# A change to a kernel

A Trainium2 kernel in raw Bass. Each change is traced through the code before it is run; then its result is given, and at the end why.

## The inputs

From the reference program:

~~~python
kernel_name = 'mk_xattn_ffn_d1_seqx_r4_57d4df'
~~~

The reference program's inputs, by name, type and shape:

~~~text
x: float32 [16, 112, 256]
ctx_1024: float32 [16, 375, 256]
mask_BxS2_ik0: int32 [16, 375]
L0_xattn_Wq: float32 [256, 256]
L0_xattn_bq: float32 [256]
L0_xattn_Wk: float32 [256, 256]
L0_xattn_bk: float32 [256]
L0_xattn_Wv: float32 [256, 256]
L0_xattn_bv: float32 [256]
L0_xattn_Wo: float32 [256, 256]
L0_xattn_bo: float32 [256]
L0_ffn_router_w: float32 [256, 8]
L0_ffn_w1: float32 [8, 256, 512]
L0_ffn_w2: float32 [8, 512, 256]
~~~

## The kernel

This version passes the check below. Parts that the changes do not touch are left out, as marked.

~~~python
from contextlib import ExitStack
import concourse.bass as bass
from concourse import mybir
F32 = mybir.dt.float32
F32R = mybir.dt.float32r
I32 = mybir.dt.int32
U8 = mybir.dt.uint8
ALU = mybir.AluOpType
ACT = mybir.ActivationFunctionType
AX = mybir.AxisListType
P = 128
B, S, D = 16, 112, 256
C = 375
CP = C + 1
H, DK = 16, 16
E, F = 8, 512
KD = D // P
# ... lines 18 to 21 left out
QUADS = H // 4
T = B * S
NT = T // P
GB = 4
NG = B // GB
SG = GB * S
TG = 2 * P
NTG = T // TG
TOP = 2
STEPS = T * TOP // TG + E - 1
# ... lines 32 to 40 left out
RINGS = 3
VC = 32
MAGIC = 0x5f3759df
BK_ST, BK_MAX, BK_KV, BK_OUT = 0, 3, 5, 7
# ... lines 45 to 55 stand in the diff
def ctx_home(n):
    return n if n < 2 else (0, 2, 1)[(n - 2) % 3]
def tiles_of(u):
# ... lines 59 to 64 stand in the diff
        self.par, self.turn, self.n = off % 2, i + off // 2, 2 * i + off
        self.ring, self.lap = off % RINGS, off // RINGS
    def after(self, k):
        return Batch(self.i, self.off + k)
def xattn_moe_kernel(nc, x_rows, x_tiles, ctx_t, mask, wq_t, wk_t, wv_t, wo_t, bq, bk, bv, bo,
                     router_w, w1, w2, out):
    ctx = ExitStack()
    with ctx:
        def sem(name):
            return ctx.enter_context(nc.semaphore(name))
        base = (nc.sbuf_base + 63) // 64 * 64
        cursor = {"at": base, "top": base}
        def sb(name, shape, dt=F32):
            size = 1 if dt == U8 else 4
            for n in shape[1:]:
                size *= n
            off = cursor["at"]
            cursor["at"] += (size + 63) // 64 * 64
            cursor["top"] = max(cursor["top"], cursor["at"])
            return nc.alloc_sbuf_tensor_at(name, shape, dt, offset=off)
# ... lines 85 to 90 left out
        wh = sb("attn_w_hi", [P, 4, KD, D], F32R)
# ... lines 92 to 99 stand in the diff
        bv_c = sb("bv_c", [P, KD])
# ... lines 101 to 104 left out
        pos = sb("gate_pos", [P, NT, E])
# ... lines 106 to 114 left out
        place_no = numbers[:, place_at]
        slot_no = numbers[:, slot_at].rearrange("p (c n) -> p c n", c=TOP)
        expert_reach, block_less_lane, lane_past = numbers[:, reach_at], numbers[:, block_at], numbers[:, past_at]
# ... lines 118 to 130 left out
        x2 = sb("x2", [P, NT, D])
# ... lines 132 to 136 left out
        placed = sb("placed", [P, TOP, NT, ER], F32R)
# ... lines 138 to 162 left out
        xr_at = cursor["at"]
# ... lines 164 to 186 left out
        step_no = sb("step_no", [1, STEPS, E])
# ... lines 188 to 191 left out
        xn2 = [sb(f"xn2_{p}", [P, 2, D]) for p in range(RINGS)]
# ... lines 193 to 198 left out
        y_back = sb("y_back", [P, NT, TOP, D])
        assert cursor["at"] <= weights_end, "the outputs come back where the experts' raw weights were"
        cursor["at"] = weights_end
# ... lines 202 to 207 stand in the diff
        ones = sb("ones", [P, P], F32R)
        earlier = sb("earlier", [P, P], F32R)
# ... lines 210 to 214 left out
        mo2 = sb("moments2", [P, NT, 2])
        block_start = sb("block_start", [P, E, T // TG])
        rows_below = sb("rows_below", [P, E, E])
        is_block = sb("is_block", [P, E, T // TG])
# ... lines 219 to 229 left out
        fh = [sb(f"flat_t_hi{p}", [P, KD, TG], F32R) for p in range(2)]
        fl = [sb(f"flat_t_lo{p}", [P, KD, TG], F32R) for p in range(2)]
        gates = [sb(f"gate{n}", [P, NT, E]) for n in range(7)]
        chosen = sb("chosen_experts", [P, TOP, NT, E])
        of_chosen = sb("of_chosen", [P, TOP, NT, E])
        both = sb("both_experts", [P, NT, E], F32R)
# ... lines 236 to 241 left out
        lane_of = sb("lane_of", [P, TOP, NT])
        in_block = sb("in_block", [P, TOP, NT])
        weight = sb("weight", [P, TOP, NT])
        row_var, row_rstd, minus_half = (sb(n, [P, NT]) for n in ("row_var", "row_rstd", "minus_half"))
# ... lines 246 to 254 left out
        ps = ctx.enter_context(nc.psum_tensor("ps", [P, 8, 512], F32))
# ... lines 256 to 265 left out
        q_written = [sem(f"q_written{p}") for p in range(2)]
# ... lines 267 to 270 left out
        wh_ready, wl_ready, rw_ready = (sem(n) for n in (
# ... lines 272 to 282 left out
        st_done, pf_ready, pv_done = (sem(n) for n in (
# ... lines 284 to 286 left out
        th_ready, tl_ready = (sem(n) for n in (
            "th_ready", "tl_ready"))
        stats_ready, mom_ready, std_ready, rstd_ready, xn_ready = (sem(n) for n in (
            "stats_ready", "mom_ready", "std_ready", "rstd_ready", "xn_ready"))
        xt_done, xh_ready, xl_ready = (sem(n) for n in (
            "xt_done", "xh_ready", "xl_ready"))
        qproj_done, qf_ready, qh_ready, ql_ready = (sem(n) for n in (
            "qproj_done", "qf_ready", "qh_ready", "ql_ready"))
        xb_ready, oproj_done, resid_added, chain_step = (sem(n) for n in (
            "xb_ready", "oproj_done", "resid_added", "chain_step"))
        power_set, row_var_ready, row_rstd_ready, early_xn_ready, late_xn_ready = (sem(n) for n in (
            "power_set", "row_var_ready", "row_rstd_ready", "early_xn_ready", "late_xn_ready"))
        ft_done, fh_ready, fl_ready, logits_done = (sem(n) for n in (
            "ft_done", "fh_ready", "fl_ready", "logits_done"))
        logits_read, shifted_ready, gate_exp = (sem(n) for n in (
            "logits_read", "shifted_ready", "gate_exp"))
        h_done, hf_ready, hh_ready, hl_ready, w1h_ready, w1l_ready, w2h_ready, w2l_ready = (sem(n) for n in (
            "h_done", "hf_ready", "hh_ready", "hl_ready", "w1h_ready", "w1l_ready", "w2h_ready", "w2l_ready"))
        consts_set, tri_set, both_ready, ranked, table_ready = (sem(n) for n in (
# ... lines 306 to 314 stand in the diff
        y_done, y_copied, first_added, out_ready, out_written = (sem(n) for n in (
            "y_done", "y_copied", "first_added", "out_ready", "out_written"))
        y_scattered = [sem(f"y_scattered{p}") for p in range(2)]
        y_in = [sem(f"y_in{g}") for g in range(NTG)]
        rows_in = [sem(f"rows_in{p}") for p in range(RINGS)]
        w1_in, w2_in = (sem(n) for n in ("w1_in", "w2_in"))
# ... lines 321 to 323 left out
        def has(b):
            return not isinstance(b.n, int) or 0 <= b.n < B
# ... lines 326 to 328 left out
        def _(sp):
# ... lines 330 to 423 left out
            for p in range(2):
                sp.wait_ge(q_written[p], 96 * NG // 2)
            for b in range(B):
                if b == 10:
                    sp.wait_ge(qproj_done, 2 * NG)
                    sp.dma_start(x2[:, :, :], x_tiles.rearrange("n p d -> p n d")).then_inc(x2_in, 16)
# ... lines 430 to 432 left out
            def write_rows(u):
                if u < 6:
                    sp.wait_ge(early_xn_ready, u + 1)
                else:
# ... lines 437 to 443 stand in the diff
            sp.dma_start(w1_all[:, :, :].rearrange("p e (k n) -> p (e k) n", k=KD),
# ... lines 445 to 452 left out
            for p in range(2):
                sp.wait_ge(y_scattered[p], 32 * ((STEPS - p + 1) // 2))
            for g in range(NTG):
                sp.dma_start(y_back[:, 2 * g:2 * g + 2, :, :],
                             y_rows[TOP + TOP * TG * g:TOP + TOP * TG * (g + 1), :]
                             .rearrange("(n p c) d -> p n c d", p=P, c=TOP)).then_inc(y_in[g], 16)
            sp.wait_ge(out_written, 16 * NTG)
        @block.gpsimd
        def _(pool):
# ... lines 462 to 476 left out
            def key_low(b):
                pool.wait_ge(kh_ready, b.n + 1)
                if not early(b, 1):
                    before = b.after(-1)
# ... lines 481 to 503 left out
            def fill(numbers):
                for n in numbers:
                    what, value = fills[n]
                    pool.memset(what.bitcast(F32), value).then_inc(filled, 1)
                    pool.wait_ge(filled, n + 1)
# ... lines 509 to 541 left out
            def constants():
                pool.wait_ge(kf_ready, 2 * B)
                pool.memset(minus_half[:, :], -0.5).then_inc(power_set, 1)
                pool.memset(ones[:, :].bitcast(F32), 1.0)
                pool.memset(zero_row[:, :], 0.0).then_inc(tri_set, 1)
                pool.wait_ge(tri_set, 1)
# ... lines 548 to 583 stand in the diff
                    pool.wait_ge(x2_in, 16)
                    pool.wait_ge(vo_bias_in, 16)
# ... lines 586 to 607 stand in the diff
                    pool.wait_ge(rt_done, t.n - RINGS + 1)
# ... lines 609 to 625 left out
        def _(act):
# ... lines 627 to 659 left out
            def attn_high(b):
                act.wait_ge(at_done, b.n + 1)
                for k in range(KD):
                    act.activation(th[:, k, S * b.n:S * (b.n + 1)], ps[:, BK_AT, S * k:S * (k + 1)], ACT.Identity,
                                   bias=bv_c[:, k:k + 1]).then_inc(th_ready, 1)
# ... lines 665 to 669 left out
            def out_copy(b):
                act.wait_ge(pv_done, QUADS * (b.n + 1))
                if not early(b, 1):
                    act.wait_ge(ott_done, b.n)
                act.copy(ot[:, :], ps[:, BK_OUT, 0:QUADS * S]).then_inc(ot_ready, 1)
# ... lines 675 to 692 left out
            second = first.after(1)
# ... lines 694 to 715 left out
            q_high(3)
# ... lines 717 to 723 stand in the diff
                    key_high(b.after(2))
                if has(b.after(3)):
# ... lines 726 to 742 left out
            def flat_high(u):
                act.wait_ge(ft_done, u + 1)
                if u >= 2:
                    act.wait_ge(logits_done, u - 1)
                n = P * UNITS[u][1]
                act.copy(fh[u % 2][:, :, 0:n], ps[:, BK_FLAT[u % 2], 0:KD * n].rearrange("p (k n) -> p k n", k=KD))\
# ... lines 749 to 771 stand in the diff
                    act.wait_ge(h_done, t.n - 1)
                act.copy(fh[t.par][:, :, :], ps[:, BK_T + t.par, :].rearrange("p (k n) -> p k n", k=KD))\
# ... lines 774 to 783 left out
            def silu(t):
# ... lines 785 to 788 left out
                src = ps[:, 2 * t.par:2 * t.par + 2, :].rearrange("p a (b n) -> p (a b) n", b=2)
                act.activation(hf[t.par][:, :, :], src, ACT.Silu).then_inc(hf_ready, 1)
# ... lines 791 to 804 left out
            def step(t):
                if is_step(t.after(1)):
                    w1_high(t.after(1))
                    rows_high(t.after(1))
                if is_step(t):
                    silu(t)
# ... lines 811 to 817 stand in the diff
                step(Batch(0, n))
# ... lines 819 to 823 left out
        def _(dve):
# ... lines 825 to 828 left out
            def keys(b, t):
# ... lines 830 to 834 left out
                dve.scalar_tensor_tensor(out=kf[:, t, :], in0=ps[:, BK_KV + t, 0:CP], scalar=bk_c[:, t:t + 1],
                                         in1=keep[:, b.n, :], op0=ALU.add, op1=ALU.mult).then_inc(kf_ready, 1)
            def attn_low(b):
                dve.wait_ge(th_ready, KD * (b.n + 1))
                for k in range(KD):
                    col = slice(S * b.n, S * (b.n + 1))
                    dve.scalar_tensor_tensor(out=tl[:, k, col], in0=ps[:, BK_AT, S * k:S * (k + 1)],
                                             scalar=bv_c[:, k:k + 1], in1=th[:, k, col].bitcast(F32),
                                             op0=ALU.add, op1=ALU.subtract).then_inc(tl_ready, 1)
# ... lines 844 to 859 left out
            def normalise(b):
                dve.wait_ge(ott_done, b.n + 1)
                o = ps[0:S, BK_KV + 1, :].rearrange("p (q a d) -> p q a d", q=HALF, a=2)
                r = rsum[:, :].rearrange("p (q a) -> p q a", a=2)
                dve.reciprocal(r, o[:, :, :, DK]).then_inc(rsum_ready, 1)
                dve.wait_ge(rsum_ready, b.n + 1)
                if not early(b, 1):
                    dve.wait_ge(at_done, b.n)
                dve.tensor_tensor(ah[:, :].rearrange("p (a q d) -> p q a d", a=2, q=HALF), o[:, :, :, 0:DK],
                                  rsum[:, :].rearrange("p (q a b) -> p q a b", a=2, b=1)
                                  .to_broadcast([S, HALF, 2, DK]), ALU.mult).then_inc(an_ready, 1)
# ... lines 871 to 901 left out
            second, third = first.after(1), first.after(2)
# ... lines 903 to 929 left out
            keys(third, 0)
# ... lines 931 to 937 stand in the diff
                n_steps[0] += 1
                ins.then_inc(chain_step, 1)
                dve.wait_ge(chain_step, n_steps[0])
            def residual(u):
                tiles = tiles_of(u)
                dve.wait_ge(oproj_done, u + 1)
                dve.wait_ge(xb_ready, tiles.start // 2 + 1)
                dve.tensor_tensor(x2[:, tiles, :],
                                  ps[:, BK_PROJ[u], 0:D * UNITS[u][1]].rearrange("p (n d) -> p n d", d=D),
                                  x2[:, tiles, :], ALU.add).then_inc(resid_added, 1)
            def row_stats(u):
                dve.wait_ge(resid_added, u + 1)
# ... lines 950 to 965 stand in the diff
                    normalise(before)
                if has(after):
                    maxima(after, range(11, 14))
# ... lines 969 to 974 stand in the diff
                if has(b.after(3)):
# ... lines 976 to 980 left out
                if has(before):
                    attn_low(before)
# ... lines 983 to 992 stand in the diff
                n = P * UNITS[u][1]
                dve.tensor_tensor(fl[u % 2][:, :, 0:n],
                                  ps[:, BK_FLAT[u % 2], 0:KD * n].rearrange("p (k n) -> p k n", k=KD),
# ... lines 996 to 1026 stand in the diff
                dve.wait_ge(both_ready, 1)
                step(dve.tensor_reduce(early_sum[:, :], both[:, 0:EARLY_NT, :].bitcast(F32).rearrange("p n e -> p e n"),
                                       AX.X, ALU.add))
                dve.tensor_copy(both_early[:, :], early_sum[:, :]).then_inc(both_ready, 1)
# ... lines 1031 to 1060 stand in the diff
            def blocks_of_lanes():
                dve.wait_ge(sel_set, 1)
                step(dve.tensor_scalar(lane_table[:, :], blocks[:, :], float(TG // P), -float(REACH), ALU.mult, ALU.add))
# ... lines 1064 to 1067 left out
            def read_lanes():
                dve.wait_ge(lanes_filled, 1)
                dve.tensor_copy(lane_tokens[0:ER, :], ps[0:ER, BK_PLACED, 0:P]).then_inc(lanes_read, 1)
            def list_tokens():
# ... lines 1072 to 1076 left out
                dve.tensor_tensor(slot_i[:, :], ps[:, BK_TOKEN, 0:NB], spare[:, :], ALU.add).then_inc(slots_ready, 1)
# ... lines 1078 to 1105 left out
            def w1_low(t):
# ... lines 1107 to 1110 left out
                dve.tensor_tensor(w1l[t.par][:, :, :], w1_all[:, bass.ds(experts[t.n], 1), :]
                                  .rearrange("p a (k n) -> p (a k) n", k=KD), w1h[t.par][:, :, :].bitcast(F32),
                                  ALU.subtract).then_inc(w1l_ready, 1)
            def w2_low(t):
                dve.wait_ge(w2h_ready, t.n + 1)
                dve.tensor_tensor(w2l[t.par][:, :, :], w2_all[:, bass.ds(experts[t.n], 1), :]
                                  .rearrange("p a (k n) -> p (a k) n", k=KF), w2h[t.par][:, :, :].bitcast(F32),
                                  ALU.subtract).then_inc(w2l_ready, 1)
            def h_low(t):
                dve.wait_ge(hh_ready, t.n + 1)
                dve.tensor_tensor(hl[t.par][:, :, :], hf[t.par][:, :, :], hh[t.par][:, :, :].bitcast(F32),
                                  ALU.subtract).then_inc(hl_ready, 1)
            def expert_step(t):
# ... lines 1124 to 1126 left out
                    rows_low(after)
# ... lines 1128 to 1187 stand in the diff
            list_tokens()
            plan_steps()
            for n in range(-1, STEPS + 1):
# ... lines 1191 to 1203 left out
        def _(pe):
            def product(o, terms, first=True, final=True):
                for n, (lhs, rhs) in enumerate(terms):
                    last = pe.matmul(o, lhs, rhs, start=first and n == 0, stop=final and n == len(terms) - 1)
                return last
# ... lines 1209 to 1264 left out
            def quad_scores(b, j):
                if j == 0:
                    pe.wait_ge(mx_stacked[b.ring], 32 * (b.lap + 1))
                if not (early(b, 1) and j < 1):
                    pe.wait_ge(pf_ready, QUADS * b.n + j)
                for k3 in range(KT):
                    for q in range(2):
                        last = pe.matmul(ps[0:CT, BK_ST + k3, 2 * S * q:2 * S * (q + 1)],
                                         ks[b.ring][0:ROWS, 2 * j + q, k3 * CT:(k3 + 1) * CT],
                                         qs[b.ring][0:ROWS, 2 * j + q, :], start=True, stop=True)
                last.then_inc(st_done, 1)
            def quad_outputs(b, j):
# ... lines 1277 to 1287 left out
            def out_transpose(b):
                pe.wait_ge(ot_ready, b.n + 1)
                if has(b.after(2)):
                    pe.wait_ge(vx_ready, 2 * b.n + 5)
                else:
                    pe.wait_ge(resid_added, 4 if has(b.after(1)) else 6)
                for j in range(QUADS):
                    last = pe.transpose(ps[0:S, BK_KV + 1, P * j:P * (j + 1)], ot[:, S * j:S * (j + 1)], ident[:, :])
                last.then_inc(ott_done, 1)
            def attn_transpose(b):
                pe.wait_ge(an_ready, b.n + 1)
                if has(b.after(2)):
# ... lines 1300 to 1305 stand in the diff
            def project_output(u):
# ... lines 1307 to 1312 left out
                elif u in (1, 3):
                    pe.wait_ge(an_ready, B - 3 + u // 2)
                elif u == 4:
# ... lines 1316 to 1322 stand in the diff
                    last = product(ps[:, BK_PROJ[u], D * a:D * (a + 1)],
# ... lines 1324 to 1326 left out
            def flat_transpose(u):
# ... lines 1328 to 1333 left out
                elif u == 1:
                    pe.wait_ge(resid_added, 5)
                else:
                    pe.wait_ge(logits_read, u - 1)
                n = UNITS[u][1]
# ... lines 1339 to 1354 stand in the diff
                def heads(*numbers):
                    if has(after):
# ... lines 1357 to 1449 left out
            pe.wait_ge(qf_ready, KD * NG)
            for b in range(B - 1):
                turn(Batch(0, b))
            def rank_early():
                pe.wait_ge(tri_set, 2)
                pe.wait_ge(both_ready, 1)
# ... lines 1456 to 1461 stand in the diff
                                     stop=n == EARLY_NT - 2)
                last.then_inc(ranked, 1)
            def rank_late():
                pe.wait_ge(both_ready, 3)
                late = NT - EARLY_NT
# ... lines 1467 to 1486 stand in the diff
                pe.wait_ge(lane_blocks_ready, 1)
                pe.matmul(ps[:, BK_TOKEN, 0:NB], lane_tokens[0:ER, :], block_of_lane[0:ER, :], start=True, stop=True)\
# ... lines 1489 to 1520 left out
            def step(t):
                if is_step(t):
                    hidden(t)
                if is_step(t.after(1)):
                    rows_transpose(t.after(1))
# ... lines 1526 to 1569 stand in the diff
def kernel(x, ctx_1024, mask_BxS2_ik0, L0_xattn_Wq, L0_xattn_bq, L0_xattn_Wk, L0_xattn_bk, L0_xattn_Wv,
# ... lines 1571 to 1606 left out
~~~

## The check

Each version is built for the chip and then run in the instruction-level simulator with its race detector on. The run must end, and the outputs must be finite and agree with the reference within bounds. A version can fail by a data race, a semaphore race, a deadlock, NaN or inf, wrong values, a read of memory that it has not written, or a refusal by the build. The simulator fills memory that was never written with NaN and refuses most reads of bytes that still belong to an earlier tile. The race detector takes semaphore waits and drains, with what follows from them, as order. Queue order serves between TensorE's matmuls and transposes, except in the row-tile case below; on another engine it does not order a compute instruction's write after an earlier compute instruction's read, whatever the distance. It also counts as data races, when nothing orders them, two engines on one PSUM bank and 32-partition quadrant, reads included; two matmuls from different row tiles of one tiling mode into one bank and quadrant; and two Pool instructions in which different Q7 cores both read or both write the same 16 partitions, the cores being counted from each operand's start partition. A wait on an engine's compute instruction covers its earlier compute instructions. Most reads of SBUF or PSUM bytes last written under another tensor's name are refused, padding included.

## Change 1, to the kernel above

~~~diff
--- before.py
+++ after.py
@@ -45,11 +45,12 @@
 BK_AT = BK_MAX + 1
 BK_T, BK_Y = 6, 4
 UNITS = ((0, 2), (2, 2), (4, 2), (6, 2), (8, 2), (10, 2), (12, 1), (13, 1))
-GROUPS = ((0, 4), (4, 2), (6, 1), (7, 1))
-BK_PROJ = (5, 6, 5, 6, 5, 6, 0, 1)
+XN_RINGS = 6
+BK_PROJ = (5, 6, 5, 6, 5, 6, 4, 0)
 BK_FLAT = (3, 5)
-BK_RANK, BK_LATE, BK_PLACED, BK_TOKEN = 2, 0, 1, 3
-EARLY_NT = 12
+BK_RANK, BK_LATE, BK_PLACED, BK_TOKEN = 2, 1, 7, 6
+EARLY_NT = 10
+POOL_LANES = (11, 2)
 REACH = T // P
 ER = E * REACH
 N_FILLS = 8
@@ -59,6 +60,9 @@
     return slice(UNITS[u][0], UNITS[u][0] + UNITS[u][1])
 def last_batch(u):
     return (P * tiles_of(u).stop - 1) // S
+def lanes_of(part):
+    tiles = (range(EARLY_NT), range(EARLY_NT, NT))[part]
+    return [(c, n) for c in range(TOP) for n in tiles]
 class Batch:
     def __init__(self, i, off):
         self.i, self.off = i, off
@@ -92,8 +96,8 @@
         wl = sb("attn_w_lo", [P, 4, KD, D], F32R)
         expert_odd_end = cursor["at"]
         rw_raw = sb("router_raw", [P, KD, E])
-        rwh = sb("router_hi", [P, KD, E], F32R)
-        rwl = sb("router_lo", [P, KD, E], F32R)
+        rw = sb("router_parts", [P, KD, 2 * E], F32R)
+        reach = sb("reach", [1, E], F32R)
         bo_b = sb("bo_b", [P, D])
         bq_c = sb("bq_c", [P, KD])
         bk_c = sb("bk_c", [P, KD])
@@ -202,6 +206,8 @@
         yo = [sb(f"y_out{p}", [P, 2, D]) for p in range(2)]
         assert cursor["at"] <= xr_at, "the outputs lie where the probabilities were"
         cursor["at"] = xr_at
+        xn2 += [sb(f"xn2_{p}", [P, 2, D]) for p in range(RINGS, XN_RINGS)]
+        cursor["at"] = xr_at
         is_place = sb("is_place", [P, TOP, NT, P], F32R)
         assert cursor["at"] <= last_ring_end, "places lie where the last ring was"
         cursor["at"] = last_ring_end
@@ -306,9 +312,10 @@
             "consts_set", "tri_set", "both_ready", "ranked", "table_ready"))
         numbers_set, sel_set, zero_written = (sem(n) for n in (
             "numbers_set", "sel_set", "zero_written"))
-        xn_written = [sem(f"xn_written{p}") for p in range(RINGS)]
-        lanes_known, lanes_ready, places_ready = (sem(n) for n in (
-            "lanes_known", "lanes_ready", "places_ready"))
+        xn_written = [sem(f"xn_written{p}") for p in range(XN_RINGS)]
+        pool_lanes, dve_lanes = (sem(n) for n in ("pool_lanes", "dve_lanes"))
+        lanes_known, places_ready = (sem(n) for n in (
+            "lanes_known", "places_ready"))
         lanes_filled, lanes_read, lane_blocks_ready, tokens_listed, list_ready, slots_ready = (sem(n) for n in (
             "lanes_filled", "lanes_read", "lane_blocks_ready", "tokens_listed", "list_ready", "slots_ready"))
         rt_done, rh_ready, rl_ready = (sem(n) for n in ("rt_done", "rh_ready", "rl_ready"))
@@ -437,7 +444,7 @@
                     sp.wait_ge(late_xn_ready, u - 5)
                 tiles = tiles_of(u)
                 sp.dma_start(xn_rows[1 + P * tiles.start:1 + P * tiles.stop, :].rearrange("(n p) d -> p n d", p=P),
-                             xn2[u % RINGS][:, 0:UNITS[u][1], :]).then_inc(xn_written[u % RINGS], 16)
+                             xn2[u % XN_RINGS][:, 0:UNITS[u][1], :]).then_inc(xn_written[u % XN_RINGS], 16)
             for u in range(0, 4):
                 write_rows(u)
             sp.wait_ge(st_done, QUADS * B)
@@ -548,36 +555,33 @@
                 pool.affine_select(out=earlier[:, :], in_=ones[:, :].bitcast(F32), compare_op=ALU.is_gt, fill=0.0, base=0,
                                    pattern=[[1, P]], channel_multiplier=-1).then_inc(tri_set, 1)
                 pool.wait_ge(numbers_set, 2)
+                pool.tensor_copy(reach[:, :], expert_reach[0:1, :])
                 pool.tensor_scalar(lane_sel[:, :], lane_past, 0.0, None, ALU.is_ge).then_inc(sel_set, 1)
             def add_bias(g):
                 pair = slice(2 * g, 2 * g + 2)
                 pool.tensor_tensor(x2[:, pair, :], x2[:, pair, :],
                                    bo_b[:, :].rearrange("p (a n) -> p a n", a=1).to_broadcast([P, 2, D]),
                                    ALU.add).then_inc(xb_ready, 1)
-            def roots(g):
-                first, n = GROUPS[g]
-                tiles = slice(tiles_of(first).start, tiles_of(first + n - 1).stop)
-                if g == 0:
+            def roots(u):
+                tiles = tiles_of(u)
+                if u == 0:
                     pool.wait_ge(power_set, 1)
-                pool.wait_ge(row_var_ready, g + 1)
+                pool.wait_ge(row_var_ready, u + 1)
                 pool.tensor_tensor(row_rstd[:, tiles], row_var[:, tiles], minus_half[:, tiles], ALU.pow)\
                     .then_inc(row_rstd_ready, 1)
             def normalise_rows(u):
-                pool.wait_ge(row_rstd_ready, 1 if u < 4 else 2)
-                if u >= RINGS:
-                    pool.wait_ge(ft_done, u - RINGS + 1)
-                    pool.wait_ge(xn_written[u % RINGS], 16)
+                pool.wait_ge(row_rstd_ready, u + 1)
+                if u == RINGS:
+                    pool.wait_ge(st_done, QUADS * (B - 1))
                 for a, n in enumerate(range(tiles_of(u).start, tiles_of(u).stop)):
-                    last = pool.tensor_scalar(xn2[u % RINGS][:, a, :], x2[:, n, :], mo2[:, n, 0:1], row_rstd[:, n:n + 1],
+                    last = pool.tensor_scalar(xn2[u % XN_RINGS][:, a, :], x2[:, n, :], mo2[:, n, 0:1], row_rstd[:, n:n + 1],
                                               ALU.subtract, ALU.mult)
                 last.then_inc(early_xn_ready, 1)
-            def lanes(tiles, known):
-                pool.wait_ge(lanes_known, known)
-                for c in range(TOP):
-                    for n in range(tiles.start, tiles.stop):
-                        last = pool.tensor_scalar(placed[:, c, n, :], place_no[:, 0:ER], lane_of[:, c, n:n + 1],
-                                                  slot_no[:, c, n:n + 1], ALU.is_equal, ALU.mult)
-                last.then_inc(lanes_ready, 1)
+            def lanes(part):
+                pool.wait_ge(lanes_known, part + 1)
+                for c, n in lanes_of(part)[:POOL_LANES[part]]:
+                    pool.tensor_scalar(placed[:, c, n, :], place_no[:, 0:ER], lane_of[:, c, n:n + 1],
+                                       slot_no[:, c, n:n + 1], ALU.is_equal, ALU.mult).then_inc(pool_lanes, 1)
             for b in range(B + 1):
                 turn(Batch(0, b))
                 if b == B - 4:
@@ -586,22 +590,21 @@
                     constants()
                     for g in range(NT // 2):
                         add_bias(g)
-            roots(0)
-            for u in range(0, 4):
+            for u in range(5):
+                roots(u)
                 normalise_rows(u)
-            roots(1)
-            for u in range(4, 6):
-                normalise_rows(u)
-            roots(2)
-            roots(3)
-            lanes(slice(0, EARLY_NT), 1)
-            lanes(slice(EARLY_NT, NT), 2)
+            roots(5)
+            roots(6)
+            normalise_rows(5)
+            roots(7)
+            lanes(0)
+            lanes(1)
             def row_of(index, t, a):
                 return bass.IndirectOffsetOnAxis(ap=index[:, 2 * t.n + a:2 * t.n + a + 1], axis=0)
             def gather_rows(t):
                 if early(t, 1):
-                    for p in range(RINGS):
-                        pool.wait_ge(xn_written[p], 16 * len(range(p, len(UNITS), RINGS)))
+                    for p in range(XN_RINGS):
+                        pool.wait_ge(xn_written[p], 16 * len(range(p, len(UNITS), XN_RINGS)))
                     pool.wait_ge(zero_written, 16)
                     pool.wait_ge(list_ready, 1)
                 if not early(t, RINGS):
@@ -717,7 +720,7 @@
             key_high(first.after(2))
             attn_weight(3)
             act.wait_ge(rw_in, 16)
-            act.copy(rwh[:, :, :], rw_raw[:, :, :]).then_inc(rw_ready, 1)
+            act.copy(rw[:, :, 0:E], rw_raw[:, :, :]).then_inc(rw_ready, 1)
             def turn(b):
                 after, before = b.after(1), b.after(-1)
                 if has(b.after(2)) and b.n:
@@ -749,23 +752,20 @@
                     .then_inc(fh_ready, 1)
             for b in range(B - 1):
                 turn(Batch(0, b))
-            end, last = Batch(0, B), Batch(0, B - 1)
+            last = Batch(0, B - 1)
+            flat_high(0)
             out_copy(last.after(-1))
             exps(last, 0)
+            attn_high(last.after(-1))
             exps(last, 1)
-            attn_high(last.after(-1))
             exps(last, 2)
-            flat_high(0)
+            flat_high(1)
             exps(last, 3)
-            flat_high(1)
+            out_copy(last)
             flat_high(2)
-            out_copy(last)
-            flat_high(3)
-            flat_high(4)
             attn_high(last)
-            flat_high(5)
-            flat_high(6)
-            flat_high(7)
+            for u in range(3, len(UNITS)):
+                flat_high(u)
             def rows_high(t):
                 act.wait_ge(rt_done, t.n + 1)
                 if not early(t, 2):
@@ -811,7 +811,7 @@
                     w2_high(t)
                 if is_step(t.after(-1)):
                     copy_y(t.after(-1))
-            act.wait_ge(shifted_ready, 1)
+            act.wait_ge(shifted_ready, 2)
             act.activation(gates[2][:, :, :], gates[1][:, :, :], ACT.Exp).then_inc(gate_exp, 1)
             act.wait_ge(table_ready, 1)
             for n in range(-1, STEPS + 1):
@@ -931,7 +931,7 @@
             keys(third, 1)
             attn_weight_low(3)
             dve.wait_ge(rw_ready, 1)
-            dve.tensor_tensor(rwl[:, :, :], rw_raw[:, :, :], rwh[:, :, :].bitcast(F32), ALU.subtract)\
+            dve.tensor_tensor(rw[:, :, E:2 * E], rw_raw[:, :, :], rw[:, :, 0:E].bitcast(F32), ALU.subtract)\
                 .then_inc(rw_ready, 1)
             n_steps = [0]
             def step(ins):
@@ -950,16 +950,32 @@
                 for n in range(tiles_of(u).start, tiles_of(u).stop):
                     last = dve.bn_stats(st2[:, n, :], x2[:, n, :])
                 return last
-            def row_vars(g, last):
-                first, n = GROUPS[g]
-                tiles = slice(tiles_of(first).start, tiles_of(first + n - 1).stop)
-                step(last)
+            def row_vars(u):
+                tiles = tiles_of(u)
+                step(row_stats(u))
                 for n in range(tiles.start, tiles.stop):
                     last = dve.bn_aggr(mo2[:, n, :], st2[:, n, :])
                 step(last)
                 dve.tensor_scalar(row_var[:, tiles], mo2[:, tiles, 1], LN_EPS, None, ALU.add).then_inc(row_var_ready, 1)
+            def set_constants():
+                for p in range(2):
+                    dve.wait_ge(q_written[p], 96 * NG // 2)
+                for b in range(T // TG):
+                    dve.memset(block_start[:, :, b:b + 1], float(TG * b))
+                for e in range(E):
+                    if e:
+                        dve.memset(rows_below[:, e, 0:e], float(TG))
+                    dve.memset(rows_below[:, e, e:E], 0.0)
+                for n in range(STEPS):
+                    last = dve.memset(step_no[:, n, :], float(n))
+                last.then_inc(consts_set, 1)
+                dve.wait_ge(consts_set, 1)
             def turn(b):
                 after, before = b.after(1), b.after(-1)
+                if b.n == 2:
+                    set_constants()
+                if b.n == B - 2:
+                    row_vars(0)
                 if has(after):
                     maxima(after, range(0, 11))
                 if has(before):
@@ -969,6 +985,8 @@
                 if has(b.after(3)):
                     keys(b.after(3), 0)
                 else:
+                    if b.n == B - 2:
+                        row_vars(1)
                     residual(2 * (b.n - B + 3) + 0)
                 if has(after):
                     maxima(after, range(14, H))
@@ -983,10 +1001,11 @@
             for b in range(B - 1):
                 turn(Batch(0, b))
             def normalise_late(u):
-                dve.wait_ge(row_rstd_ready, u - 3)
-                dve.wait_ge(xn_written[u % RINGS], 16 * (u // RINGS))
+                dve.wait_ge(row_rstd_ready, u + 1)
+                dve.wait_ge(xn_written[u % XN_RINGS], 16)
+                dve.wait_ge(ft_done, u - XN_RINGS + 1)
                 n = tiles_of(u).start
-                dve.tensor_scalar(xn2[u % RINGS][:, 0, :], x2[:, n, :], mo2[:, n, 0:1], row_rstd[:, n:n + 1],
+                dve.tensor_scalar(xn2[u % XN_RINGS][:, 0, :], x2[:, n, :], mo2[:, n, 0:1], row_rstd[:, n:n + 1],
                                   ALU.subtract, ALU.mult).then_inc(late_xn_ready, 1)
             def flat_low(u):
                 dve.wait_ge(fh_ready, u + 1)
@@ -996,31 +1015,31 @@
                                   fh[u % 2][:, :, 0:n].bitcast(F32), ALU.subtract).then_inc(fl_ready, 1)
             def read_logits(u):
                 dve.wait_ge(logits_done, u + 1)
-                dve.tensor_copy(logits[:, tiles_of(u), :],
-                                ps[:, BK_FLAT[u % 2], 0:E * UNITS[u][1]].rearrange("p (n e) -> p n e", e=E))\
-                    .then_inc(logits_read, 1)
+                dve.tensor_reduce(logits[:, tiles_of(u), :], ps[:, BK_FLAT[u % 2], 0:2 * E * UNITS[u][1]]
+                                  .rearrange("p (n h e) -> p n e h", h=2, e=E), AX.X, ALU.add).then_inc(logits_read, 1)
             logits, shifted, expd, rest, t0, t1, cw = gates
             picked, second = chosen[:, 0, :, :], chosen[:, 1, :, :]
             c0, c1, c2, c3 = gcol
             def wide2(col, tiles=slice(0, NT)):
                 n = tiles.stop - tiles.start
                 return col[:, tiles].rearrange("p (n a) -> p n a", a=1).to_broadcast([P, n, E])
-            def first_of(src, col, dst, tiles):
-                step(dve.tensor_tensor(t0[:, tiles, :], src[:, tiles, :], wide2(col, tiles), ALU.is_equal))
-                step(dve.tensor_tensor(t1[:, tiles, :], t0[:, tiles, :], pos[:, tiles, :], ALU.mult))
+            def first_of(less, dst, tiles):
+                step(dve.scalar_tensor_tensor(out=t1[:, tiles, :], in0=less[:, tiles, :], scalar=0.0,
+                                              in1=pos[:, tiles, :], op0=ALU.is_equal, op1=ALU.mult))
                 step(dve.tensor_reduce(c1[:, tiles], t1[:, tiles, :], AX.X, ALU.max))
                 step(dve.tensor_tensor(dst[:, tiles, :], t1[:, tiles, :], wide2(c1, tiles), ALU.is_equal))
             def find_two(tiles, units):
                 dve.wait_ge(logits_read, units)
                 step(dve.tensor_reduce(c0[:, tiles], logits[:, tiles, :], AX.X, ALU.max))
-                last = dve.tensor_tensor(shifted[:, tiles, :], logits[:, tiles, :], wide2(c0, tiles), ALU.subtract)
-                if tiles.stop == NT:
-                    last.then_inc(shifted_ready, 1)
-                first_of(logits, c0, picked, tiles)
+                less = dve.tensor_tensor(shifted[:, tiles, :], logits[:, tiles, :], wide2(c0, tiles), ALU.subtract)
+                less.then_inc(shifted_ready, 1)
+                dve.wait_ge(shifted_ready, 1 if tiles.start == 0 else 2)
+                first_of(shifted, picked, tiles)
                 step(dve.scalar_tensor_tensor(out=rest[:, tiles, :], in0=picked[:, tiles, :], scalar=-3.0e38,
-                                              in1=logits[:, tiles, :], op0=ALU.mult, op1=ALU.add))
+                                              in1=shifted[:, tiles, :], op0=ALU.mult, op1=ALU.add))
                 step(dve.tensor_reduce(c2[:, tiles], rest[:, tiles, :], AX.X, ALU.max))
-                first_of(rest, c2, second, tiles)
+                step(dve.tensor_tensor(t0[:, tiles, :], rest[:, tiles, :], wide2(c2, tiles), ALU.subtract))
+                first_of(t0, second, tiles)
                 dve.tensor_tensor(both[:, tiles, :], picked[:, tiles, :], second[:, tiles, :], ALU.add)\
                     .then_inc(both_ready, 1)
             def count_early():
@@ -1031,30 +1050,35 @@
             def each_choice(src, tiles):
                 n = tiles.stop - tiles.start
                 return src[:, tiles, :].rearrange("p (a n) e -> p a n e", a=1).to_broadcast([P, TOP, n, E])
-            def place_rows(tiles, bank, rankings):
+            def place_rows(part, tiles, bank):
                 n = tiles.stop - tiles.start
-                dve.wait_ge(ranked, rankings)
+                dve.wait_ge(ranked, part + 1)
                 dve.wait_ge(numbers_set, 2)
-                step(dve.tensor_tensor(t0[:, tiles, :], ps[:, bank, 0:n * E].rearrange("p (n e) -> p n e", e=E),
-                                       expert_reach.rearrange("p (a e) -> p a e", a=1).to_broadcast([P, n, E]),
-                                       ALU.add))
-                step(dve.tensor_tensor(of_chosen[:, :, tiles, :], each_choice(t0, tiles), chosen[:, :, tiles, :], ALU.mult))
+                ranks = ps[:, bank, 0:n * E].rearrange("p (a n e) -> p a n e", a=1, e=E).to_broadcast([P, TOP, n, E])
+                step(dve.tensor_tensor(of_chosen[:, :, tiles, :], ranks, chosen[:, :, tiles, :], ALU.mult))
                 step(dve.tensor_reduce(place[:, :, tiles], of_chosen[:, :, tiles, :], AX.X, ALU.add))
                 step(dve.tensor_copy(place_i[:, :, tiles], place[:, :, tiles]))
                 step(dve.tensor_scalar(block_i[:, :, tiles], place_i[:, :, tiles], 7, None, ALU.logical_shift_right))
                 dve.tensor_copy(lane_of[:, :, tiles], block_i[:, :, tiles]).then_inc(lanes_known, 1)
-                dve.wait_ge(lanes_known, 1 if tiles.start == 0 else 2)
+                dve.wait_ge(lanes_known, part + 1)
                 step(dve.scalar_tensor_tensor(out=in_block[:, :, tiles], in0=lane_of[:, :, tiles], scalar=-float(P),
                                               in1=place[:, :, tiles], op0=ALU.mult, op1=ALU.add))
+            def lanes(part):
+                for c, n in lanes_of(part)[POOL_LANES[part]:]:
+                    dve.tensor_scalar(placed[:, c, n, :], place_no[:, 0:ER], lane_of[:, c, n:n + 1],
+                                      slot_no[:, c, n:n + 1], ALU.is_equal, ALU.mult).then_inc(dve_lanes, 1)
             def places_in_block(c, tiles):
                 n = tiles.stop - tiles.start
+                if tiles.start == 0 and c == 0:
+                    for p in range(RINGS, XN_RINGS):
+                        dve.wait_ge(xn_written[p], 16)
                 dve.tensor_tensor(is_place[:, c, tiles, :],
                                   in_block[:, c, tiles].rearrange("p (n a) -> p n a", a=1).to_broadcast([P, n, P]),
                                   place_no.rearrange("p (n a) -> p n a", n=1).to_broadcast([P, n, P]),
                                   ALU.is_equal).then_inc(places_ready, 1)
             def count_blocks():
                 dve.wait_ge(ranked, 2)
-                step(dve.tensor_tensor(is_block[:, :, :], ps[:, BK_LATE, 2 * E:3 * E]
+                step(dve.tensor_tensor(is_block[:, :, :], ps[:, BK_LATE, (NT - EARLY_NT) * E:(NT - EARLY_NT + 1) * E]
                                        .rearrange("p (e a) -> p e a", a=1)
                                        .to_broadcast([P, E, T // TG]), block_start[:, :, :], ALU.is_gt))
                 step(dve.tensor_reduce(blocks[:, :], is_block[:, :, :], AX.X, ALU.add))
@@ -1128,60 +1152,51 @@
                 if is_step(t):
                     h_low(t)
                     w2_low(t)
-            for b in range(T // TG):
-                dve.memset(block_start[:, :, b:b + 1], float(TG * b))
-            for e in range(E):
-                if e:
-                    dve.memset(rows_below[:, e, 0:e], float(TG))
-                dve.memset(rows_below[:, e, e:E], 0.0)
-            for n in range(STEPS):
-                last = dve.memset(step_no[:, n, :], float(n))
-            last.then_inc(consts_set, 1)
-            dve.wait_ge(consts_set, 1)
             early_tiles, late_tiles = slice(0, EARLY_NT), slice(EARLY_NT, NT)
             last = Batch(0, B - 1)
-            for u in range(3):
-                row_stats(u)
-            row_vars(0, row_stats(3))
+            row_vars(2)
+            flat_low(0)
+            row_vars(3)
             normalise(last.after(-1))
             residual(4)
-            row_stats(4)
+            row_vars(4)
             attn_low(last.after(-1))
-            residual(5)
-            row_vars(1, row_stats(5))
-            flat_low(0)
             read_logits(0)
             flat_low(1)
+            residual(5)
+            row_vars(5)
+            residual(6)
+            row_vars(6)
             read_logits(1)
+            normalise(last)
             flat_low(2)
+            normalise_late(6)
+            attn_low(last)
+            flat_low(3)
             read_logits(2)
-            residual(6)
-            row_vars(2, row_stats(6))
-            normalise(last)
-            flat_low(3)
+            residual(7)
+            row_vars(7)
             read_logits(3)
             flat_low(4)
-            attn_low(last)
+            flat_low(5)
             read_logits(4)
-            flat_low(5)
-            normalise_late(6)
+            normalise_late(7)
+            find_two(early_tiles, 5)
+            count_early()
             read_logits(5)
-            residual(7)
-            row_vars(3, row_stats(7))
             flat_low(6)
-            find_two(early_tiles, 6)
-            count_early()
-            normalise_late(7)
+            flat_low(7)
+            place_rows(0, early_tiles, BK_RANK)
             read_logits(6)
-            flat_low(7)
-            place_rows(early_tiles, BK_RANK, 1)
             read_logits(7)
             find_two(late_tiles, 8)
+            lanes(0)
             for c in range(TOP):
                 places_in_block(c, early_tiles)
-            place_rows(late_tiles, BK_LATE, 2)
+            place_rows(1, late_tiles, BK_LATE)
             for c in range(TOP):
                 places_in_block(c, late_tiles)
+            lanes(1)
             count_blocks()
             blocks_of_lanes()
             read_lanes()
@@ -1300,6 +1315,8 @@
                     pe.wait_ge(max_read, H * (b.n + 3))
                 else:
                     pe.wait_ge(tl_ready, KD * b.n)
+                    if not has(b.after(1)):
+                        pe.wait_ge(resid_added, 7)
                 for k in range(KD):
                     last = pe.transpose(ps[:, BK_AT, S * k:S * (k + 1)], ah[:, k * P:(k + 1) * P], ident[0:S, 0:S])
                 last.then_inc(at_done, 1)
@@ -1316,7 +1333,7 @@
                     pe.wait_ge(resid_added, 3)
                 elif u == 5:
                     pe.wait_ge(an_ready, B - 1)
-                else:
+                elif u == 7:
                     pe.wait_ge(pf_ready, QUADS * B)
                 for a, n in enumerate(range(tiles_of(u).start, tiles_of(u).stop)):
                     m = slice(n * P, (n + 1) * P)
@@ -1339,16 +1356,18 @@
                 for k in range(KD):
                     for a in range(n):
                         at = P * (n * k + a)
-                        last = pe.transpose(ps[:, BK_FLAT[u % 2], at:at + P], xn2[u % RINGS][:, a, k * P:(k + 1) * P],
+                        last = pe.transpose(ps[:, BK_FLAT[u % 2], at:at + P], xn2[u % XN_RINGS][:, a, k * P:(k + 1) * P],
                                             ident[:, :])
                 last.then_inc(ft_done, 1)
             def route(u):
                 pe.wait_ge(fl_ready, u + 1)
                 for a in range(UNITS[u][1]):
                     m = slice(a * P, (a + 1) * P)
-                    last = product(ps[:, BK_FLAT[u % 2], E * a:E * (a + 1)],
-                                   [(x[u % 2][:, k, m], w[:, k, :]) for k in range(KD)
-                                    for x, w in ((fh, rwh), (fh, rwl), (fl, rwh))])
+                    for k in range(KD):
+                        pe.matmul(ps[:, BK_FLAT[u % 2], 2 * E * a:2 * E * (a + 1)], fh[u % 2][:, k, m], rw[:, k, :],
+                                  start=k == 0, stop=False)
+                        last = pe.matmul(ps[:, BK_FLAT[u % 2], 2 * E * a:2 * E * a + E], fl[u % 2][:, k, m],
+                                         rw[:, k, 0:E], start=False, stop=k == KD - 1)
                 last.then_inc(logits_done, 1)
             def turn(b):
                 after, before = b.after(1), b.after(-1)
@@ -1456,6 +1475,9 @@
                 wide = EARLY_NT * E
                 pe.matmul(ps[:, BK_RANK, 0:wide], earlier[:, :], both[:, 0:EARLY_NT, :].rearrange("p n e -> p (n e)"),
                           start=True, stop=False)
+                pe.wait_ge(sel_set, 1)
+                pe.matmul(ps[:, BK_RANK, 0:wide].rearrange("p (n e) -> p n e", e=E), ones[0:1, :],
+                          reach.rearrange("p (a e) -> p a e", a=1).to_broadcast([1, EARLY_NT, E]), start=False, stop=False)
                 for n in range(EARLY_NT - 1):
                     last = pe.matmul(ps[:, BK_RANK, (n + 1) * E:wide].rearrange("p (n e) -> p n e", e=E), ones[:, :],
                                      both[:, n:n + 1, :].to_broadcast([P, EARLY_NT - 1 - n, E]), start=False,
@@ -1467,20 +1489,29 @@
                 cols = ps[:, BK_LATE, 0:(late + 1) * E].rearrange("p (n e) -> p n e", e=E)
                 pe.matmul(cols, ones[:, :], both_early[:, :].rearrange("p (a e) -> p a e", a=1)
                           .to_broadcast([P, late + 1, E]), start=True, stop=False)
+                pe.matmul(cols[:, 0:late, :], ones[0:1, :],
+                          reach.rearrange("p (a e) -> p a e", a=1).to_broadcast([1, late, E]), start=False, stop=False)
                 pe.matmul(cols[:, 0:late, :], earlier[:, :], both[:, EARLY_NT:NT, :], start=False, stop=False)
                 for n in range(late):
                     last = pe.matmul(cols[:, n + 1:late + 1, :], ones[:, :],
                                      both[:, EARLY_NT + n:EARLY_NT + n + 1, :].to_broadcast([P, late - n, E]),
                                      start=False, stop=n == late - 1)
                 last.then_inc(ranked, 1)
-            def fill_lanes(tiles):
-                pe.wait_ge(lanes_ready, 1 if tiles.start == 0 else 2)
-                for c in range(TOP):
-                    pe.wait_ge(places_ready, (0 if tiles.start == 0 else TOP) + c + 1)
-                    for n in range(tiles.start, tiles.stop):
-                        last = pe.matmul(ps[0:ER, BK_PLACED, 0:P], placed[:, c, n, :], is_place[:, c, n, :],
-                                         start=c == 0 and n == 0, stop=c == TOP - 1 and n == NT - 1)
-                if tiles.stop == NT:
+            def fill_lanes(part):
+                def fill(c, n, first, final):
+                    return pe.matmul(ps[0:ER, BK_PLACED, 0:P], placed[:, c, n, :], is_place[:, c, n, :],
+                                     start=first, stop=final)
+                both_choices = lanes_of(part)
+                on_pool, on_dve = both_choices[:POOL_LANES[part]], both_choices[POOL_LANES[part]:]
+                dve_before = 0 if part == 0 else TOP * EARLY_NT - POOL_LANES[0]
+                pe.wait_ge(places_ready, TOP * (part + 1))
+                pe.wait_ge(dve_lanes, dve_before + len(on_dve))
+                for a, (c, n) in enumerate(on_dve):
+                    last = fill(c, n, part == 0 and a == 0, False)
+                for a, (c, n) in enumerate(on_pool):
+                    pe.wait_ge(pool_lanes, (0 if part == 0 else POOL_LANES[0]) + a + 1)
+                    last = fill(c, n, False, part == 1 and a == len(on_pool) - 1)
+                if part == 1:
                     last.then_inc(lanes_filled, 1)
             def list_rows():
                 pe.wait_ge(lanes_read, 1)
@@ -1526,44 +1557,45 @@
                 if is_step(t.after(-1)):
                     expert_out(t.after(-1))
             last = Batch(0, B - 1)
-            quad_outputs(last.after(-1), 2)
-            quad_outputs(last.after(-1), 3)
+            before = last.after(-1)
+            quad_outputs(before, 2)
+            flat_transpose(0)
+            quad_outputs(before, 3)
             quad_scores(last, 0)
+            out_transpose(before)
             project_output(4)
-            out_transpose(last.after(-1))
+            attn_transpose(before)
             quad_scores(last, 1)
             quad_outputs(last, 0)
+            route(0)
+            quad_scores(last, 2)
+            flat_transpose(1)
+            quad_outputs(last, 1)
             project_output(5)
-            attn_transpose(last.after(-1))
-            quad_scores(last, 2)
-            flat_transpose(0)
-            quad_outputs(last, 1)
-            flat_transpose(1)
             quad_scores(last, 3)
-            route(0)
+            quad_outputs(last, 2)
+            project_output(6)
+            quad_outputs(last, 3)
+            route(1)
+            out_transpose(last)
             flat_transpose(2)
-            quad_outputs(last, 2)
-            route(1)
             flat_transpose(3)
-            quad_outputs(last, 3)
-            project_output(6)
+            attn_transpose(last)
             route(2)
+            project_output(7)
+            route(3)
             flat_transpose(4)
-            out_transpose(last)
-            route(3)
             flat_transpose(5)
-            attn_transpose(last)
             route(4)
+            route(5)
             flat_transpose(6)
-            route(5)
-            project_output(7)
+            flat_transpose(7)
+            rank_early()
             route(6)
-            rank_early()
-            flat_transpose(7)
             route(7)
-            fill_lanes(slice(0, EARLY_NT))
             rank_late()
-            fill_lanes(slice(EARLY_NT, NT))
+            fill_lanes(0)
+            fill_lanes(1)
             list_rows()
             for n in range(-1, STEPS + 1):
                 step(Batch(0, n))
~~~

### Trace

1. The diff in order.
 - Constants: `XN_RINGS = 6`; `BK_PROJ` 6/7 move to banks 4/0; late ranks move from bank 0 to 1, `BK_PLACED` from 1 to 7, `BK_TOKEN` from 3 to 6; `EARLY_NT = 10`; `POOL_LANES = (11, 2)`.
 - `rw` [P,KD,16] replaces `rwh`/`rwl`; `reach` [1,8] is new.
 - xn2_3..5 are placed at `xr_at`, under `is_place`.
 - Semaphores: six `xn_written`; `pool_lanes`/`dve_lanes` replace `lanes_ready`.
 - SP: xn2 index. Pool: reach copy, roots per unit, lanes split.
 - ACT: `rw`, tail order, `shifted_ready` 2.
 - DVE: `rw`, per-unit variances, `set_constants` in turn 2, row_vars in turn 14, logits by reduce, `find_two` on shifted logits, ranks straight from PSUM, lanes, tail order.
 - PE: waits in `attn_transpose` and `project_output`, 16-column route, reach matmuls, `fill_lanes`, tail order.

2. xn2 rings. Units 0..5 use slots 0..5, unit 6 slot 0, unit 7 slot 1. `normalise_late` waits `xn_written[u % XN_RINGS]` 16 and `ft_done` 1 or 2, so the store and the transpose of the old unit are done. Pool waits `st_done, QUADS * (B - 1)` = 60 before unit 3, which ends batch 14's scores; batch 14 has ring 2, the last. The three new slots take 6144 bytes and `is_place` 2*14*128*4 = 14336, already asserted to fit. Before `is_place`, DVE waits `xn_written` 3..5, and `read_logits(7)` orders the transposes. What else shares that range is left out.

3. Router. `rw[:, k, :]` gives 16 columns: fh·hi and fh·lo; the second matmul adds fl·hi into 0:8. k=0 starts, k=1 does not. Tile a=1 starts at column 16 and clears bits of the bank, but group a=0 is complete and its data stays, as the Trainium skill's PSUM page states. The reduce over h sums columns e and 8+e. The values agree. No matmul with `stop` writes columns 8:16, but the same page says that flag has no effect on hardware.

4. Reach. Is `reach` written before PE reads it? Pool copies it before the instruction with `sel_set`, and `rank_early` waits `sel_set` 1, which covers earlier Pool work. Lane numbers need 14·128·e = 1792e, at most 12544 = 49·256, a short mantissa, so F32R holds it. The K=1 matmul uses `ones[0:1, :]` and `reach`, both on partition 0. `rank_late` adds reach only to 0:late; totals stay at 4·8 = 32..40, which is what `count_blocks` now reads.

5. Two-expert choice. `shifted` is zero at the maximum; `rest` subtracts 3e38 at the picked one; `t0 = rest - c2` is zero at the second. `shifted_ready` counts 1 then 2, and ACT waits 2. `both_ready` is 1 (early), 2 (sum), 3 (late), matching the PE waits.

6. Lanes. Part 0 has 20 pairs, 11 on Pool and 9 on DVE; part 1 has 8, 2 and 6. PE waits `dve_lanes` 9, then 9+6 = 15; `pool_lanes` 1..11, then 12, 13. `places_ready` is 2, then 4. One start at the first DVE pair of part 0, one stop at the last Pool pair of part 1. Counts close.

7. Tail, run by hand. `flat_transpose(0)` needs `row_vars(0)` from DVE's turn 14. ACT then does flat_high(0), out_copy(14), exps(15,0). DVE: row_vars 2, flat_low(0), row_vars 3, normalise(14). PE reaches attn_transpose(14) with `an_ready` 15. `project_output(6)` comes after quad_outputs(15,2), which needs exps(15,2), before ACT's `flat_high(1)`. DVE's residual(6) then runs, read_logits(1) finds route(1), and normalise(15) frees attn_transpose(15). `flat_transpose(7)` waits `logits_read` 6 from `read_logits(5)`, which stands after `count_early` and before `place_rows(0, ...)`; `rank_early` follows on PE. No cycle appears. Pool's turns up to 16 are left out; whether one waits on batch 15's scores is not visible.

8. Banks 4 and 0. Bank 4 was read by attn_high(14) and attn_low(14); unit 6's last batch is 1663//112 = 14, so its operand `tl` is complete only after attn_low(14). The opening waits of `project_output` are left out. `attn_transpose(15)` waits `resid_added, 7`, after residual(6) read bank 4. Bank 0 waits `pf_ready` 64. Both fit.

9. Banks 1, 2, 7. Bank 1 is free after `pf_ready` 64 on PE; hidden(0) overwrites it much later. Bank 7 was read by out_copy(15), and PE passed `ot_ready` 16. DVE reads it in `read_lanes`, and PE waits `lanes_read`. Closed.

10. Bank 6, written by `list_rows` into `ps[:, BK_TOKEN, 0:NB]`. Earlier user: normalise(15), ordered by `an_ready` 16. Next user: `rows_transpose(0)`, since ACT reads `BK_T + t.par` with BK_T = 6. Is DVE's last read of the token bank ordered before it?
 The read is `dve.tensor_tensor(slot_i[:, :], ps[:, BK_TOKEN, 0:NB], spare[:, :], ALU.add).then_inc(slots_ready, 1)`, the last line of `list_tokens`. The gather waits `list_ready`, a different semaphore from the one this read raises. Its increment is in lines left out, apparently earlier in the same function.
 PE's first expert trip is n = -1: `hidden` is skipped and `rows_transpose(t.after(1))` runs for step 0. Its data chain is tokens_listed → list_ready → gather DMA → rows_in. None of these edges carries `slots_ready`.
 Before the change the token bank was 3. Bank 3 is first rewritten by hidden of step 1 (ACT reads banks 2*par and 2*par+1), which needs DVE's later low parts, so DVE's read was covered. Moving to bank 6 loses that cover, and the diff adds no wait to `rows_transpose`. Its own waits are left out; one on a later DVE event would close this, but none was needed earlier.

11. Time does not help: the gather takes microseconds, so the value read is right, but between two engines the detector takes only semaphore waits and drains, with what follows from them, as order. A PE write and a DVE read of one bank and quadrant with no order is a conflict.

12. `set_constants` in turn 2 writes `block_start`, `rows_below` and `step_no`, which were written after the loop. It waits `q_written`, so the author tied some of those bytes to the queries' staging. What else lay there is left out; this stays open as a smaller risk of the same kind.

13. Weighing. The counts, the arithmetic and the visible tail close. The strongest fault is bank 6: DVE's `slot_i` read against PE's first row transpose, ordered only by `list_ready`, which appears to precede that read. The early constants are second. Forecast: a data race on the token bank, with a pass possible if an unseen wait in `rows_transpose` or the gather covers `slots_ready`.

Verdict before the run: it fails with a data race (chance of passing: 40 in 100).

### Result

The version failed with a data race.

~~~text
PsumBankConflict: PSUM bank conflict (core 0): PE WRITE(ps) and the earlier DVE READ(ps) both use PSUM bank 6, partitions 0-31, and nothing orders them: the earlier instruction is DVE instruction #634 and engine PE is only synchronized with DVE instructions through #632.
Prior Instruction I-3576 : DVE TensorTensor wait:S[chain_step]>=54 out=[dt.int32@slot_of_row_146_set:[[42, 128], [1, 42]]] in=[dt.float32@ps_set+3072:[[4096, 128], [1, 42]], dt.float32@spare_193_set:[[42, 128], [1, 42]]] op=AluOpType.add  update:S[slots_ready]++1
Current Instruction I-7205 :  PE Matmult wait:S[rows_in0]>=32 out=[dt.float32@ps_set+3072:[[4096, 128], [1, 128]]] in=[dt.float32@ident_49_set:[[128, 128], [1, 128]], dt.float32@rows0_120_set:[[512, 128], [1, 128]]] start_tensor_calc=True stop_tensor_calc=True is_transpose=True tile_size=(128, 128) tile_position=(0, 0) 
~~~

## Trying a fix

Step 10 found it: DVE #634 is the `slot_i` read of bank 6, raising `slots_ready`. PE's I-7205, waiting on `rows_in0`, is ordered only through #632. PE must wait for `slots_ready` 1; before the step loop is the one printed place ahead of `rows_transpose`.

~~~diff
--- before.py
+++ after.py
@@ -1598,4 +1598,5 @@
             fill_lanes(1)
             list_rows()
+            pe.wait_ge(slots_ready, 1)
             for n in range(-1, STEPS + 1):
                 step(Batch(0, n))
~~~

The wait stands between the token matmul and the first row transpose, and `slots_ready` is raised by the very read in the message, so the bank 6 pair becomes ordered. DVE reaches `list_tokens` with nothing more needed from PE than `list_rows`, so no cycle shows, and one increment satisfies count 1. Banks 1 and 7 are already covered by `lanes_read`. What remains is a hidden fault in the expert loop or in the values. Chance of passing: 86 in 100.

The patched version passed the check.

The run confirms that PE's wait on `slots_ready` closes the reported pair and that no second fault shows in the check; the patched version was not run on a chip. It cures the fault and keeps bank 6, giving up only PE's freedom to pass that read. It is not "the one printed place": `step` prints `rows_transpose(t.after(1))`, where the wait also fits. That `list_tokens` needs nothing more from PE rests partly on left-out lines.

## Why change 1 failed

The check counts two engines on one PSUM bank and quadrant without order as a race. Before the change the token list lay in bank 3, whose likely first reuse is the hidden product of step 1, behind low parts that DVE makes after this read.

The Trainium skill's PSUM page makes such an overlap a `PSUM_COLLISION`, with mostly wrong data for the reader. Whether the two overlap on a chip is unclear: the gather delays the transpose, but does not order it after this read.

The trace in hindsight. Step 10 decided it and holds. It leaned on left-out lines: where `list_ready` is raised, and the waits of `rows_transpose`. Step 11's "the value read is right" was a guess that no run settles. Step 9 names bank 2 in its heading but never traces it. The smaller risk of step 12, the early `set_constants`, stands in the patched version too, so the check found no race there; the tail order of step 7 and the Pool turns it left open also stand in that version.

To carry over. When a PSUM bank constant is changed, find the next access by another engine to the same bank and quadrant, read or write, and follow its waits back to the last access to the old contents: a data chain that leaves from an earlier instruction of that access's engine does not cover it.
